# A change to a kernel

A Trainium2 kernel in raw Bass. Each change is traced through the code before it is run; then its result is given, and at the end why.

## The inputs

From the reference program:

~~~python
kernel_name = 'mk_conv_attn_hybrid_d2_conv_nchw128_12ba79'
~~~

The reference program's inputs, by name, type and shape:

~~~text
x: float32 [4, 128, 64, 64]
L0_conv_norm_w: float32 [128]
L0_conv_norm_b: float32 [128]
L0_conv_Wq: float32 [128, 128]
L0_conv_bq: float32 [128]
L0_conv_Wk: float32 [128, 128]
L0_conv_bk: float32 [128]
L0_conv_Wv: float32 [128, 128]
L0_conv_bv: float32 [128]
L0_conv_Wo: float32 [128, 128]
L0_conv_bo: float32 [128]
L1_attn_Wq: float32 [128, 128]
L1_attn_bq: float32 [128]
L1_attn_Wk: float32 [128, 128]
L1_attn_bk: float32 [128]
L1_attn_Wv: float32 [128, 128]
L1_attn_bv: float32 [128]
L1_ffn_router_w: float32 [128, 8]
L1_ffn_router_b: float32 [8]
L1_ffn_expert_w: float32 [8, 128, 128]
L1_ffn_expert_b: float32 [8, 128]
~~~

## The kernel

This version passes the check below. Parts that the changes do not touch are left out, as marked.

~~~python
import concourse.bass as bass
from concourse import mybir
from contextlib import ExitStack
def conv_attn_hybrid_kernel(nc, x, norm_w, norm_b, wq, bq, wk, bk, wv, bv_rows, wo, bo,
                            l1_wqT, l1_bq, l1_wkvT, l1_bkv_rows, router_w, router_b_rows,
                            expert_w, expert_b9, c_ident, c_center, c_mean, c_group, c_sel, c_lower,
                            c_edges, out):
    fp32, bf16, fp16, i32 = mybir.dt.float32, mybir.dt.bfloat16, mybir.dt.float16, mybir.dt.int32
    ALU = mybir.AluOpType
    ACT = mybir.ActivationFunctionType
    AX = mybir.AxisListType
    B, C, N = x.shape
    P = 128
    T = 512
    NCH = N // T
    NALL = B * NCH
    KT = N // P
    KG = 1024
    NG = N // KG
    SLOTS = (T // P) * NG
    HQ = 256
    UNIT = 8
    DELAY = 4
    PV_START = 11
    SIDE_START = 27
    IMG = NCH * SLOTS
    LEAD = 3
    RP, RH = 5, 3
    E = router_w.shape[1]
    GPARTS = 3
    GROW = 32
    GROWS = GPARTS * GROW
    NB = N // 256
    GN_EPS = LN_EPS = 1e-5
    XHAT_MAX = float(4 * N) ** 0.5
    TOP = 32768.0
    PTOP = 16384.0
    RSQRT_SEED = float(0x5F3759DF)
    RSQRT_STEPS = 16
    SETUP_STEPS = 26
    PREP_STEPS = NCH + 23
    GATE_STEPS = 15
    LAG = 4
    GATE_STEP = 8
    KEY_LEAD, QUERY_LEAD = 2, 3
    VALUE_SLOT, STAT_SLOT, GROUP_SLOT, NORM_SLOT = 5, 3, 5, 7
    ctx = ExitStack()
    with ctx:
        def sb(name, shape, dt=fp32):
            return ctx.enter_context(nc.sbuf_tensor(name, shape, dt))
        def pb(name, shape):
            return ctx.enter_context(nc.psum_tensor(name, shape, fp32))
        def sem(name):
            return ctx.enter_context(nc.semaphore(name))
# ... lines 55 to 58 left out
        lower = sb("lower", [P, E * E])
# ... lines 60 to 99 left out
        xt = [sb(f"xt{k}", [P, T]) for k in range(2)]
        y = sb("y", [P, T])
        tsum, nmean, tsq, noff = ([sb(f"{n}{k}", [P, 4]) for k in range(2)] for n in ("tsum", "nmean", "tsq", "noff"))
# ... lines 103 to 109 left out
        t1 = sb("t1", [P, 2, T])
        lg, ex, em, gt, gr = (sb(n, [P, 4, E]) for n in ("lg", "ex", "em", "gt", "gr"))
        lm, es, er = (sb(n, [P, 4]) for n in ("lm", "es", "er"))
        rank = sb("rank", [P, 4, E])
        gparts = sb("gparts", [P, 4, P], bf16)
        gT = sb("gT", [P, T], bf16)
        zg = sb("zg", [P, 2, T])
        osb = zg[:, 0, :]
        ob = sb("ob", [P, T])
        above, equal = (ob[:, i * 4 * E * E:(i + 1) * 4 * E * E].rearrange("p (a n) -> p a n", a=4) for i in range(2))
        psS = pb("psS", [P, 2, KG])
        psO = pb("psO", [P, T])
        ps0 = pb("ps0", [P, T])
        ps1 = pb("ps1", [P, T])
        ps2 = pb("ps2", [P, T])
# ... lines 125 to 132 left out
        q_made, q_high, q_low = sem("q_made"), sem("q_high"), sem("q_low")
# ... lines 134 to 139 left out
        pv_done, heads_copied, layer0_out = (sem(n) for n in ("pv_done", "heads_copied", "layer0_out"))
        tokens_turned, summed, mean_made, squared, rsqrt_step, offset_made, scaled, norm_turned, normed = (
            [sem(f"{n}{k}") for k in range(2)] for n in
            ("tokens_turned", "summed", "mean_made", "squared", "rsqrt_step", "offset_made", "scaled", "norm_turned",
             "normed"))
        l1_q_made, l1_q_stored, l1_kv_made, l1_kv_stored, edges_masked, block_summed, window_added, window_cleared = (
            sem(n) for n in ("l1_q_made", "l1_q_stored", "l1_kv_made", "l1_kv_stored", "edges_masked",
                             "block_summed", "window_added", "window_cleared"))
        window_scaled, attended, t1_ready, logits_made, gate_step, exps_made = (
            sem(n) for n in ("window_scaled", "attended", "t1_ready", "logits_made", "gate_step", "exps_made"))
        gates_turned, gates_stored, gate_spread, gated, expert_done, result_ready, stored = (
            sem(n) for n in ("gates_turned", "gates_stored", "gate_spread", "gated", "expert_done",
                             "result_ready", "stored"))
        block = ctx.enter_context(nc.Block())
# ... lines 154 to 161 left out
        CONSTS = 16 * (len(early) + len(late))
        def first_slot(n):
            return LEAD + SLOTS * n
        def side_slot(n):
            return first_slot(n) + SIDE_START - SLOTS
        SCORE_AT = {first_slot(n) + i: (n, i) for n in range(NALL) for i in range(SLOTS)}
        KEY_AT = {first_slot(NCH * b) - KEY_LEAD + g: (b, g) for b in range(B) for g in range(NG)}
        QUERY_AT = {first_slot(n) - QUERY_LEAD: n for n in range(NALL)}
        VALUE_AT = {first_slot(NCH * b) + VALUE_SLOT + 2 * g: (b, g) for b in range(B) for g in range(NG)}
        PV_AT = {first_slot(n) + PV_START + UNIT * u + s: (n, u, s)
                 for n in range(NALL) for u in range(2) for s in range(UNIT)}
        SIDE_AT = {side_slot(n) + j: (n, j) for n in range(1, NALL + 4) for j in range(SLOTS)}
        RESIDUAL_AT = {first_slot(n) + SIDE_START - 2: n for n in range(NALL)}
        END = side_slot(NALL + 3) + 2
        LOAD_AT = {first_slot(NCH * (b - 1) + t) + (-1 if t else 8): (b, t) for b in range(1, B) for t in range(NCH)}
        STAT_AT = {first_slot(NCH * (b - 1) + t) + (STAT_SLOT if t else 12): (b, t) for b in range(1, B) for t in range(NCH)}
        GROUP_AT = {first_slot(NCH * b - 1) + GROUP_SLOT: b for b in range(1, B)}
        NORM_AT = {first_slot(NCH * b - 1) + NORM_SLOT + t: (b, t) for b in range(1, B) for t in range(NCH)}
        RING = [("group", 0)]
# ... lines 181 to 189 left out
        TURN = {job: r for r, job in enumerate(RING)}
        def bank(kind, i):
            return psS[:, TURN[kind, i] % 2, :]
        def has(n, lag):
            return lag <= n < NALL + lag
        def attend_step(n):
            return 1 if n == NALL + 1 else 13
        def ln1(n, j, after):
            if has(n, 2) and j == attend_step(n) + after:
                return n - 2
            if has(n, 3) and j + SLOTS == attend_step(n - 1) + after:
                return n - 3
            return None
        @block.sync
        def _(sp):
            def load_x(b, t):
                if b:
                    sp.wait_ge(q_made, NCH * (b - 1) + t + 1)
                    sp.wait_ge(v_made, NG * (b - 1) + t // 2 + 1)
                tile = slice(t * T, (t + 1) * T)
                sp.dma_start(h[:, tile], x[bass.ds(b, 1), :, tile].rearrange("a c n -> (a c) n")).then_inc(x_loaded[t], 16)
            def load_residual(n):
                if n >= 2:
                    sp.wait_ge(t1_ready, n - 1)
                c = n % NCH
                sp.dma_start(tt[:, n % 2, :], x[bass.ds(n // NCH, 1), :, c * T:(c + 1) * T].rearrange("a c n -> (a c) n")
                             ).then_inc(residual_loaded, 16)
            def store(m):
                sp.wait_ge(result_ready, m + 1)
                c = m % NCH
                sp.dma_start(out[bass.ds(m // NCH, 1), :, c * T:(c + 1) * T].rearrange("a c n -> (a c) n"),
                             ob[:, :]).then_inc(stored, 16)
            def turn(n, i):
                u, g = i // UNIT, i % NG
                k = SLOTS * n + i
                if i % UNIT == 0 and n:
                    sp.wait_ge(pv_done, UNIT * (2 * (n - 1) + u + 1))
                sp.wait_ge(low_split, k + 1)
                at = (i // NG) % 2 * P
                sp.dma_start_transpose(turned_p[:, u, g, :, at:at + P],
                                       split[:, k % RH, :, :].rearrange("p a n -> p (a n)")).then_inc(turned[k % RH], 16)
            for t in range(NCH):
                load_x(0, t)
            for dst, src in early:
                sp.dma_start(dst, src).then_inc(consts_loaded, 16)
            sp.wait_ge(setup_step, SETUP_STEPS)
            for slot in range(END):
                if slot - DELAY in SCORE_AT:
                    turn(*SCORE_AT[slot - DELAY])
                if slot in LOAD_AT:
                    load_x(*LOAD_AT[slot])
                if slot in SIDE_AT:
                    n, j = SIDE_AT[slot]
                    if j == 1 and has(n, 4):
                        store(n - 4)
                if slot in RESIDUAL_AT:
                    load_residual(RESIDUAL_AT[slot])
            sp.wait_ge(stored, 16 * NALL)
        def rsqrt_seed(eng, s, step, base, k):
            eng.tensor_scalar(s[1].bitcast(i32), s[0].bitcast(i32), 1, None, ALU.logical_shift_right).then_inc(step, 1)
            eng.wait_ge(step, base + k + 1)
            eng.tensor_scalar(s[3].bitcast(i32), s[1].bitcast(i32), -1.0, RSQRT_SEED, ALU.mult, ALU.add).then_inc(step, 1)
            eng.tensor_scalar(s[0], s[0], -0.5, None, ALU.mult).then_inc(step, 1)
            return k + 3
        def rsqrt_newton(eng, s, step, base, k, halves):
            for _ in range(3):
# ... lines 256 to 259 left out
                eng.wait_ge(step, base + k + 2)
                eng.tensor_tensor(s[1], s[2], halves, ALU.add).then_inc(step, 1)
                eng.wait_ge(step, base + k + 3)
                eng.tensor_tensor(s[3], s[3], s[1], ALU.mult).then_inc(step, 1)
# ... lines 264 to 266 left out
        def _(pool):
            nc.gpsimd.memset(ones, 1.0).then_inc(consts_made, 1)
            nc.gpsimd.memset(halves[:, :], 1.5).then_inc(consts_made, 1)
            nc.gpsimd.memset(sel[:, :, :], 0.0).then_inc(consts_made, 1)
            nc.gpsimd.memset(eb_s[:, :], 0.0).then_inc(consts_made, 1)
            def ln_mean(k, m):
                pool.wait_ge(summed[k], m + 1)
                nc.gpsimd.tensor_scalar(nmean[k][:, :], tsum[k][:, :], -1.0 / C, None, ALU.mult).then_inc(mean_made[k], 1)
            def ln_rsqrt(k, m):
                s = [rsm[k][:, i, :] for i in range(4)]
                assert rsqrt_newton(nc.gpsimd, s, rsqrt_step[k], RSQRT_STEPS * m, 4, halves[:, :]) == RSQRT_STEPS
                pool.wait_ge(rsqrt_step[k], RSQRT_STEPS * m + RSQRT_STEPS)
                nc.gpsimd.tensor_tensor(noff[k][:, :], nmean[k][:, :], s[3], ALU.mult).then_inc(offset_made[k], 1)
            def mask_edges(m):
                pool.wait_ge(l1_kv_stored, 2 * m + 2)
                for s in (0, 1):
                    last = nc.gpsimd.tensor_tensor(v3[:, :, 2 * s, :], v3[:, :, 1, :],
                                                   edges[:, s, :].unsqueeze(2).to_broadcast([P, 4, P]), ALU.mult)
                last.then_inc(edges_masked, 1)
            def side(n, j):
                if ln1(n, j, 1) is not None:
                    ln_mean(1, ln1(n, j, 1))
                if ln1(n, j, 3) is not None:
                    ln_rsqrt(1, ln1(n, j, 3))
                if has(n, 1):
                    if j == 1:
                        ln_mean(0, n - 1)
                    if j == 3:
                        ln_rsqrt(0, n - 1)
                    if j == 9:
                        mask_edges(n - 1)
            pool.wait_ge(consts_loaded, CONSTS)
            pool.wait_ge(consts_made, 6)
            for slot in range(END):
                if slot in SIDE_AT:
                    side(*SIDE_AT[slot])
        @block.scalar
        def _(act):
            for dst, src in late:
                act.dma_start(dst, src).then_inc(consts_loaded, 16)
            act.wait_ge(consts_loaded, CONSTS)
            act.wait_ge(consts_made, 4)
            nc.scalar.activation(sel[0:E * GPARTS, :, :].rearrange("p a n -> p (a n)"), self32, ACT.Copy).then_inc(consts_made, 1)
            nc.scalar.activation(identb[:, :], ident[:, :], ACT.Copy).then_inc(consts_made, 1)
            nc.scalar.activation(cabs, cols[:, 0:4], ACT.Abs).then_inc(abs_made, 1)
            for i, src in enumerate((wq_s, wk_s)):
                nc.scalar.activation(wabs[:, i, :], src[:, :], ACT.Abs).then_inc(abs_made, 1)
            act.wait_ge(setup_step, 3)
            nc.scalar.activation(wabs[:, 2, :], wvo_s[:, :], ACT.Abs).then_inc(abs_made, 1)
            act.wait_ge(setup_step, SETUP_STEPS)
            def normalise(b, t):
                if t == 0:
                    act.wait_ge(prep_step, PREP_STEPS * b + PREP_STEPS)
                tile = h[:, t * T:(t + 1) * T]
                nc.scalar.activation(tile, tile, ACT.Identity, bias=gsm[:, 6:7], scale=gsm[:, 5:6]).then_inc(h_ready, 1)
            def key_high(b, g):
                i = NG * b + g
                act.wait_ge(k_made, i + 1)
                nc.scalar.activation(kh[:, g * KG:(g + 1) * KG], bank("keys", i), ACT.Identity, bias=bk_c).then_inc(k_high, 1)
            def query_high(n):
                act.wait_ge(q_made, n + 1)
                nc.scalar.activation(qh[:, n % 2, :], ps1[:, :], ACT.Identity, bias=bq_c).then_inc(q_high, 1)
            def value_high(b, g):
                i = NG * b + g
                act.wait_ge(v_made, i + 1)
                nc.scalar.activation(vh[:, 8 * g:8 * g + 8, :], bank("values", i).rearrange("p (a n) -> p a n", a=8),
                                     ACT.Copy).then_inc(v_high, 1)
            def part_scales(n, i):
                t = (SLOTS * n + i) // NG
                act.wait_ge(max_joined, t + 1)
                nc.scalar.activation(rescale[:, t % 2, :], nb[:, t % 2, :], ACT.Exp, scale=-1.0,
                                     bias=nbm[:, t % 2:t % 2 + 1]).then_inc(parts_scaled, 1)
            def exponentiate(n, i):
                k = SLOTS * n + i
                t, g = k // NG, k % NG
                act.wait_ge(max_taken, k + 1)
                if k >= RP:
                    act.wait_ge(low_split, k - RP + 1)
                nc.scalar.activation(probs[:, k % RP, :], bank("scores", k), ACT.Exp, scale=sc[:, :],
                                     bias=nb[:, t % 2, g:g + 1],
                                     accum_out=rowsum[:, t % 2, g:g + 1]).then_inc(probs_made, 1)
            def split_high(n, i):
                k = SLOTS * n + i
                t, g = k // NG, k % NG
                if g == 0:
                    act.wait_ge(weights_made, t + 1)
                if k >= RH:
                    act.wait_ge(turned[k % RH], 16 * (k // RH))
                nc.scalar.activation(split[:, k % RH, 0, :], probs[:, k % RP, :], ACT.Copy,
                                     scale=weight[:, t % 2, g:g + 1]).then_inc(high_split, 1)
            def copy_heads(n):
                act.wait_ge(pv_done, 2 * UNIT * (n + 1))
                if n >= 3:
                    act.wait_ge(expert_done, E * (n - 3) + E - 1)
                nc.scalar.activation(osb, psO[:, :], ACT.Identity, scale=vsc[:, :], bias=bo_c).then_inc(heads_copied, 1)
            def ln_sums(k, m):
                act.wait_ge(tokens_turned[k], m + 1)
                if m:
                    act.wait_ge(scaled[k], m)
                for u in range(4):
                    part = slice(u * P, (u + 1) * P)
                    last = nc.scalar.activation(xt[k][:, part], ps0[:, part], ACT.Copy, accum_out=tsum[k][:, u:u + 1])
                last.then_inc(summed[k], 1)
            def ln_squares(k, m):
                act.wait_ge(mean_made[k], m + 1)
                for u in range(4):
                    part = slice(u * P, (u + 1) * P)
                    last = nc.scalar.activation(y[:, part], xt[k][:, part], ACT.Square, bias=nmean[k][:, u:u + 1],
                                                accum_out=tsq[k][:, u:u + 1])
                last.then_inc(squared[k], 1)
            def ln_scale(k, m, dst):
                act.wait_ge(offset_made[k], m + 1)
                if k == 1 and m:
                    act.wait_ge(gated, E * m)
                for u in range(4):
                    part = slice(u * P, (u + 1) * P)
                    last = nc.scalar.activation(dst[:, part], xt[k][:, part], ACT.Identity, scale=rsm[k][:, 3, u:u + 1],
                                                bias=noff[k][:, u:u + 1])
                last.then_inc(scaled[k], 1)
            def ln_store(k, m, dst, src):
                act.wait_ge(norm_turned[k], m + 1)
                nc.scalar.activation(dst[:, :], src[:, :], ACT.Copy).then_inc(normed[k], 1)
            def l1_query(m):
                act.wait_ge(l1_q_made, m + 1)
                nc.scalar.activation(q1[:, m % 2, :], ps0[:, :], ACT.Identity, bias=bq1_c).then_inc(l1_q_stored, 1)
            def scale_window(m, tiles_added):
                act.wait_ge(window_added, 4 * tiles_added)
                at = (2 * (m % NCH) + 1) * P
                nc.scalar.activation(mcur[:, :, :].rearrange("p a n -> p (a n)"), mst[:, at:at + 2 * P], ACT.Copy,
                                     scale=float(C) ** -0.5).then_inc(window_scaled, 1)
            def exp_logits(m):
                act.wait_ge(gate_step, GATE_STEPS * m + 3)
                nc.scalar.activation(ex[:, :, :], em[:, :, :], ACT.Exp).then_inc(exps_made, 1)
            def store_gates(m):
                act.wait_ge(gates_turned, m + 1)
                nc.scalar.activation(gT[:, :], ps2[:, 0:T // 2].bitcast(bf16), ACT.Copy).then_inc(gates_stored, 1)
            def side(n, j):
                if has(n, 3):
                    if j == 2:
                        ln_scale(1, n - 3, z)
                    if j == 3:
                        ln_store(1, n - 3, z, ps2)
                    if j == 4:
                        exp_logits(n - 3)
                    if j == GATE_STEP - 1:
                        store_gates(n - 3)
                if has(n, 1):
                    if j == 1:
                        ln_sums(0, n - 1)
                    if j == 2:
                        ln_squares(0, n - 1)
                    if j == 5:
                        ln_scale(0, n - 1, y)
                    if j == 6:
                        ln_store(0, n - 1, y, ps0)
                    if j == 9:
                        l1_query(n - 1)
                if has(n, 2) and j == attend_step(n) - 1:
                    scale_window(n - 2, min(n, NALL))
                if ln1(n, j, 1) is not None:
                    ln_sums(1, ln1(n, j, 1))
                if ln1(n, j, 2) is not None:
                    ln_squares(1, ln1(n, j, 2))
            for t in range(NCH):
                normalise(0, t)
            for slot in range(END):
# ... lines 433 to 452 left out
        def _(dve):
# ... lines 454 to 456 left out
                def link(ins):
                    nonlocal k
                    ins.then_inc(setup_step, 1)
                    k += 1
                    dve.wait_ge(setup_step, k)
# ... lines 462 to 496 left out
            def clear_window(b):
                v.memset(mst[:, 0:2 * P], 0.0).then_inc(window_cleared, 1)
            def prep_chain(b, k0):
                def link(ins):
                    ins.then_inc(prep_step, 1)
                    link.k += 1
                    dve.wait_ge(prep_step, PREP_STEPS * b + link.k)
                link.k = k0
                return link
            def tile_statistics(b, t):
                dve.wait_ge(x_loaded[t], 16 * (b + 1))
                v.bn_stats(bstats[:, t, :], h[:, t * T:(t + 1) * T]).then_inc(prep_step, 1)
# ... lines 509 to 575 left out
            def residual(m):
                dve.wait_ge(heads_copied, m + 1)
                dve.wait_ge(residual_loaded, 16 * (m + 1))
                v.tensor_tensor(tt[:, m % 2, :], osb, tt[:, m % 2, :], ALU.add).then_inc(layer0_out, 1)
            def ln_seed(k, m):
                dve.wait_ge(squared[k], m + 1)
                s = [rsm[k][:, i, :] for i in range(4)]
                v.tensor_scalar(s[0], tsq[k][:, :], 1.0 / C, LN_EPS, ALU.mult, ALU.add).then_inc(rsqrt_step[k], 1)
                dve.wait_ge(rsqrt_step[k], RSQRT_STEPS * m + 1)
                rsqrt_seed(v, s, rsqrt_step[k], RSQRT_STEPS * m, 1)
# ... lines 586 to 592 left out
            def add_windows(m, i):
                dve.wait_ge(block_summed, 2 * m + i + 1)
                if i:
                    dve.wait_ge(window_added, 4 * m + 2)
                elif m % NCH == 0:
                    dve.wait_ge(window_cleared, m // NCH + 1)
                slot = (2 * (m % NCH) + i) * P
                have = mst[:, slot:slot + 2 * P]
                v.tensor_tensor(have, ps0[:, 0:2 * P], have, ALU.add).then_inc(window_added, 1)
                v.tensor_copy(mst[:, slot + 2 * P:slot + 3 * P], ps0[:, 2 * P:3 * P]).then_inc(window_added, 1)
            def l1_residual(m):
                dve.wait_ge(attended, m + 1)
                v.tensor_tensor(t1[:, m % 2, :], ps0[:, :], tt[:, m % 2, :], ALU.add).then_inc(t1_ready, 1)
            def gate_chain(m, k0):
                def link(ins):
                    ins.then_inc(gate_step, 1)
                    link.k += 1
                    dve.wait_ge(gate_step, GATE_STEPS * m + link.k)
                link.k = k0
                return link
            def gate_logits(m):
                dve.wait_ge(logits_made, m + 1)
                link = gate_chain(m, 0)
                link(v.tensor_tensor(lg[:, :, :], ps2[:, 0:4 * E].rearrange("p (a n) -> p a n", a=4),
                                     rb_s[:, :].unsqueeze(1).to_broadcast([P, 4, E]), ALU.add))
                link(v.tensor_reduce(lm[:, :].unsqueeze(2), lg[:, :, :], AX.X, ALU.max))
                v.tensor_tensor(em[:, :, :], lg[:, :, :], lm[:, :].unsqueeze(2).to_broadcast([P, 4, E]),
                                ALU.subtract).then_inc(gate_step, 1)
            def gate_ranks(m):
                if m:
                    dve.wait_ge(stored, 16 * m)
                link = gate_chain(m, 3)
                grid = [P, 4, E, E]
                other, own = lg[:, :, :].unsqueeze(2).to_broadcast(grid), lg[:, :, :].unsqueeze(3).to_broadcast(grid)
                v.tensor_tensor(above[:, :, :].rearrange("p a (e n) -> p a e n", e=E), other, own, ALU.is_gt)
                link(v.tensor_tensor(equal[:, :, :].rearrange("p a (e n) -> p a e n", e=E), other, own, ALU.is_equal))
                link(v.tensor_tensor(equal[:, :, :], equal[:, :, :],
                                     lower[:, :].unsqueeze(1).to_broadcast([P, 4, E * E]), ALU.mult))
                link(v.tensor_tensor(above[:, :, :], above[:, :, :], equal[:, :, :], ALU.add))
                v.tensor_reduce(rank[:, :, :].rearrange("p a n -> p (a n)").unsqueeze(2),
                                above[:, :, :].rearrange("p a (e n) -> p (a e) n", e=E), AX.X,
                                ALU.add).then_inc(gate_step, 1)
            def gate_weights(m):
                dve.wait_ge(exps_made, m + 1)
                dve.wait_ge(gate_step, GATE_STEPS * m + 7)
                link = gate_chain(m, 7)
                link(v.scalar_tensor_tensor(gt[:, :, :], rank[:, :, :], 1.5, ex[:, :, :], ALU.is_lt, ALU.mult))
                link(v.tensor_reduce(es[:, :].unsqueeze(2), gt[:, :, :], AX.X, ALU.add))
                link(v.reciprocal(er[:, :], es[:, :]))
                link(v.tensor_tensor(gt[:, :, :], gt[:, :, :], er[:, :].unsqueeze(2).to_broadcast([P, 4, E]), ALU.mult))
                part = [gparts[:, :, 0:GROWS].rearrange("p a (r n) -> p a r n", n=GROW)[:, :, :, q * E:(q + 1) * E]
                        for q in range(GPARTS)]
                thrice = [P, 4, GPARTS, E]
                link(v.tensor_copy(part[0], gt[:, :, :].unsqueeze(2).to_broadcast(thrice)))
                link(v.tensor_tensor(gr[:, :, :], gt[:, :, :], gparts[:, :, 0:E], ALU.subtract))
                link(v.tensor_copy(part[1], gr[:, :, :].unsqueeze(2).to_broadcast(thrice)))
                v.tensor_tensor(part[2], gr[:, :, :].unsqueeze(2).to_broadcast(thrice),
                                gparts[:, :, E:2 * E].unsqueeze(2).to_broadcast(thrice), ALU.subtract).then_inc(gate_step, 1)
                assert link.k + 1 == GATE_STEPS, link.k
            def gate_input(m, e):
                dve.wait_ge(gate_spread, E * m + e + 1)
                if e >= 2:
                    dve.wait_ge(expert_done, E * m + e - 1)
                v.tensor_tensor(zg[:, e % 2, :], ps2[:, :], z[:, :], ALU.mult).then_inc(gated, 1)
            def result(m):
                dve.wait_ge(expert_done, E * m + E)
                v.tensor_tensor(ob[:, :], ps1[:, :], t1[:, m % 2, :], ALU.add).then_inc(result_ready, 1)
            def side(n, j):
                if has(n, 3) and GATE_STEP <= j < GATE_STEP + E:
                    gate_input(n - 3, j - GATE_STEP)
                if has(n, 4) and j == 0:
                    result(n - 4)
                if has(n, 1):
                    if j == 0:
                        residual(n - 1)
                    if j == 3:
                        ln_seed(0, n - 1)
                    if j in (7, 8):
                        l1_keys_values(n - 1, j - 7)
                    if j in (10, 11):
                        add_windows(n - 1, j - 10)
                if has(n, 3):
                    if j == 4:
                        gate_logits(n - 3)
                    if j == 5:
                        gate_ranks(n - 3)
                    if j == 6:
                        gate_weights(n - 3)
                if has(n, 2) and j == attend_step(n):
                    l1_residual(n - 2)
                if ln1(n, j, 3) is not None:
                    ln_seed(1, ln1(n, j, 3))
            clear_window(0)
            for t in range(NCH):
                tile_statistics(0, t)
# ... lines 688 to 718 left out
        def _(pe):
# ... lines 720 to 750 left out
            def group_statistics(b):
                bank_free("group", b)
                pe.wait_ge(prep_step, PREP_STEPS * b + NCH + 2)
                mm(bank("group", b)[:, 0:2], group[:, :], chst[:, :], start=True, stop=True).then_inc(group_summed, 1)
# ... lines 755 to 762 left out
            def project_queries(n):
                c = n % NCH
                pe.wait_ge(h_ready, NCH * (n // NCH) + c + 1)
                if n > LAG:
                    pe.wait_ge(result_ready, n - LAG)
                mm(ps1[:, :], wq_s[:, :], h[:, c * T:(c + 1) * T], start=True, stop=True).then_inc(q_made, 1)
            def project_values(b, g):
                i = NG * b + g
                bank_free("values", i)
                for u in range(8):
                    at = g * KG + u * P
                    last = mm(bank("values", i)[:, u * P:(u + 1) * P], h[:, at:at + P], wvo_s[:, :], start=True, stop=True)
                last.then_inc(v_made, 1)
            def scores(n, i):
# ... lines 777 to 779 left out
                if i == 0:
                    pe.wait_ge(q_low, n + 1)
                if n % NCH == 0 and i < NG:
                    pe.wait_ge(k_low, NG * (n // NCH) + g + 1)
# ... lines 784 to 809 left out
            def turn_tokens(k, m, src, ready):
                pe.wait_ge(ready, m + 1)
                if k == 0 and m >= 2:
                    pe.wait_ge(summed[1], m - 1)
                for u in range(4):
                    last = nc.tensor.transpose(ps0[:, u * P:(u + 1) * P], src[:, u * P:(u + 1) * P], ident[:, :])
                last.then_inc(tokens_turned[k], 1)
            def turn_norm(k, m, src, dst):
                pe.wait_ge(scaled[k], m + 1)
                if k == 1 and m:
                    pe.wait_ge(gated, E * m)
                for u in range(4):
                    last = nc.tensor.transpose(dst[:, u * P:(u + 1) * P], src[:, u * P:(u + 1) * P], ident[:, :])
                last.then_inc(norm_turned[k], 1)
            def l1_queries(m):
                pe.wait_ge(l1_kv_stored, 2 * m + 2)
                mm(ps0[:, :], wq1_s[:, :], y[:, :], start=True, stop=True).then_inc(l1_q_made, 1)
# ... lines 827 to 834 left out
            def l1_block(m, i):
                pe.wait_ge(edges_masked, m + 1)
                pe.wait_ge(l1_q_stored, m + 1)
                if i:
                    pe.wait_ge(window_added, 4 * m + 2)
                for u in range(2):
                    last = mm(ps0[:, 0:3 * P], k3[:, 2 * i + u, :],
                              v3[:, 2 * i + u, :, :].rearrange("p a n -> p (a n)"), start=(u == 0), stop=(u == 1))
                last.then_inc(block_summed, 1)
            def l1_attend(m):
                pe.wait_ge(window_scaled, m + 1)
                pe.wait_ge(l1_q_stored, m + 1)
                for i in range(2):
                    last = mm(ps0[:, 2 * i * P:2 * (i + 1) * P], mcur[:, i, :], q1[:, m % 2, 2 * i * P:2 * (i + 1) * P],
                              start=True, stop=True)
                last.then_inc(attended, 1)
            def router(m):
                pe.wait_ge(normed[1], m + 1)
                for u in range(4):
                    last = mm(ps2[:, u * E:(u + 1) * E], z[:, u * P:(u + 1) * P], rw_s[:, :], start=True, stop=True)
                last.then_inc(logits_made, 1)
            def turn_gates(m):
                pe.wait_ge(gate_step, GATE_STEPS * m + GATE_STEPS)
                dst = ps2[:, 0:T // 2].bitcast(bf16)
                for u in range(4):
                    last = nc.tensor.transpose(dst[:, u * P:(u + 1) * P], gparts[:, u, :], identb[:, :])
                last.then_inc(gates_turned, 1)
            def expert_bias(m):
                pe.wait_ge(gates_stored, m + 1)
                pe.wait_ge(q_low, min(m + LAG + 1, NALL))
                mm(ps1[:, :], eb_s[:, :], gT[:, :], start=True, stop=False)
            def spread_gate(m, e):
                if e:
                    pe.wait_ge(gated, E * m + e)
                mm(ps2[:, :], sel[:, e, :], gT[:, :], start=True, stop=True).then_inc(gate_spread, 1)
            def expert(m, e):
                pe.wait_ge(gated, E * m + e + 1)
                mm(ps1[:, :], ew_s[:, e, :], zg[:, e % 2, :], start=False, stop=(e == E - 1)).then_inc(expert_done, 1)
            def side(n, j):
                if has(n, 4) and j == 0:
                    expert(n - 4, E - 1)
                if has(n, 3):
                    if j == 3:
                        turn_norm(1, n - 3, z, ps2)
                    if j == 4:
                        router(n - 3)
                    if j == GATE_STEP - 1:
                        turn_gates(n - 3)
                    if j == GATE_STEP:
                        expert_bias(n - 3)
                    if GATE_STEP <= j < GATE_STEP + E:
                        spread_gate(n - 3, j - GATE_STEP)
                    if GATE_STEP < j < GATE_STEP + E:
                        expert(n - 3, j - GATE_STEP - 1)
                if has(n, 1):
                    if j == 1:
                        turn_tokens(0, n - 1, tt[:, (n - 1) % 2, :], layer0_out)
                    if j == 6:
                        turn_norm(0, n - 1, y, ps0)
                    if j in (7, 8):
                        l1_keys_values(n - 1, j - 7)
                    if j == 9:
                        l1_queries(n - 1)
                    if j in (10, 11):
                        l1_block(n - 1, j - 10)
                if has(n, 2) and j == attend_step(n):
                    l1_attend(n - 2)
                if ln1(n, j, 1) is not None:
                    turn_tokens(1, ln1(n, j, 1), t1[:, ln1(n, j, 1) % 2, :], t1_ready)
            group_statistics(0)
            for slot in range(END):
                if slot in SCORE_AT:
# ... lines 907 to 919 left out
def kernel(**inputs):
# ... lines 921 to 923 left out
    def arr(name):
        return np.ascontiguousarray(inputs[name])
    def col(name):
        return arr(name).reshape(-1, 1)
    def rows(a, n=128):
        return np.ascontiguousarray(np.broadcast_to(a.reshape(1, -1), (n, a.size)))
# ... lines 930 to 939 left out
    lower = np.zeros((e, e), f)
    for i in range(e):
        for part in range(3):
# ... lines 943 to 948 left out
    arrays = {
# ... lines 950 to 960 left out
        "expert_b9": np.tile(np.concatenate([np.tile(arr("L1_ffn_expert_b"), (3, 1)), np.zeros((8, 128), f)]), (3, 1)),
# ... lines 962 to 966 left out
    args = [nc.dram_tensor(n, a.shape, mybir.dt.float32, kind="ExternalInput").ap() for n, a in arrays.items()]
    args.append(nc.dram_tensor("out", (b, c, hh * ww), mybir.dt.float32, kind="ExternalOutput").ap())
# ... lines 969 to 972 left out
~~~

## The check

Each version is built for the chip and then run in the instruction-level simulator with its race detector on. The run must end, and the outputs must be finite and agree with the reference within bounds. A version can fail by a data race, a semaphore race, a deadlock, NaN or inf, wrong values, a read of memory that it has not written, or a refusal by the build. The simulator fills memory that was never written with NaN and refuses most reads of bytes that still belong to an earlier tile. The race detector takes semaphore waits and drains, with what follows from them, as order. Queue order serves between TensorE's matmuls and transposes, except in the row-tile case below; on another engine it does not order a compute instruction's write after an earlier compute instruction's read, whatever the distance. It also counts as data races, when nothing orders them, two engines on one PSUM bank and 32-partition quadrant, reads included; two matmuls from different row tiles of one tiling mode into one bank and quadrant; and two Pool instructions in which different Q7 cores both read or both write the same 16 partitions, the cores being counted from each operand's start partition. A wait on an engine's compute instruction covers its earlier compute instructions. Most reads of SBUF or PSUM bytes last written under another tensor's name are refused, padding included.

## Change 1, to the kernel above

~~~diff
--- before.py
+++ after.py
@@ -24,7 +24,7 @@
     PV_START = 11
     SIDE_START = 27
     IMG = NCH * SLOTS
-    LEAD = 3
+    LEAD = 6
     RP, RH = 5, 3
     E = router_w.shape[1]
     GPARTS = 3
@@ -39,11 +39,9 @@
     RSQRT_STEPS = 16
     SETUP_STEPS = 26
     PREP_STEPS = NCH + 23
-    GATE_STEPS = 15
-    LAG = 4
-    GATE_STEP = 8
-    KEY_LEAD, QUERY_LEAD = 2, 3
-    VALUE_SLOT, STAT_SLOT, GROUP_SLOT, NORM_SLOT = 5, 3, 5, 7
+    GATE_STEPS = 7
+    KEY_LEAD, QUERY_LEAD = 2, 6
+    VALUE_SLOT, STAT_SLOT, GROUP_SLOT, NORM_SLOT = 5, 1, 3, 5
     ctx = ExitStack()
     with ctx:
         def sb(name, shape, dt=fp32):
@@ -116,7 +114,7 @@
         zg = sb("zg", [P, 2, T])
         osb = zg[:, 0, :]
         ob = sb("ob", [P, T])
-        above, equal = (ob[:, i * 4 * E * E:(i + 1) * 4 * E * E].rearrange("p (a n) -> p a n", a=4) for i in range(2))
+        above, equal = (y[:, i * 4 * E * E:(i + 1) * 4 * E * E].rearrange("p (a n) -> p a n", a=4) for i in range(2))
         psS = pb("psS", [P, 2, KG])
         psO = pb("psO", [P, T])
         ps0 = pb("ps0", [P, T])
@@ -147,6 +145,8 @@
                              "block_summed", "window_added", "window_cleared"))
         window_scaled, attended, t1_ready, logits_made, gate_step, exps_made = (
             sem(n) for n in ("window_scaled", "attended", "t1_ready", "logits_made", "gate_step", "exps_made"))
+        compared, tie_step, tied, weighed, part_step, parted = (
+            sem(n) for n in ("compared", "tie_step", "tied", "weighed", "part_step", "parted"))
         gates_turned, gates_stored, gate_spread, gated, expert_done, result_ready, stored = (
             sem(n) for n in ("gates_turned", "gates_stored", "gate_spread", "gated", "expert_done",
                              "result_ready", "stored"))
@@ -172,8 +172,8 @@
                  for n in range(NALL) for u in range(2) for s in range(UNIT)}
         SIDE_AT = {side_slot(n) + j: (n, j) for n in range(1, NALL + 4) for j in range(SLOTS)}
         RESIDUAL_AT = {first_slot(n) + SIDE_START - 2: n for n in range(NALL)}
-        END = side_slot(NALL + 3) + 2
-        LOAD_AT = {first_slot(NCH * (b - 1) + t) + (-1 if t else 8): (b, t) for b in range(1, B) for t in range(NCH)}
+        END = side_slot(NALL + 3) + 11
+        LOAD_AT = {first_slot(NCH * (b - 1) + t) + (-4 if t else 8): (b, t) for b in range(1, B) for t in range(NCH)}
         STAT_AT = {first_slot(NCH * (b - 1) + t) + (STAT_SLOT if t else 12): (b, t) for b in range(1, B) for t in range(NCH)}
         GROUP_AT = {first_slot(NCH * b - 1) + GROUP_SLOT: b for b in range(1, B)}
         NORM_AT = {first_slot(NCH * b - 1) + NORM_SLOT + t: (b, t) for b in range(1, B) for t in range(NCH)}
@@ -192,14 +192,6 @@
             return psS[:, TURN[kind, i] % 2, :]
         def has(n, lag):
             return lag <= n < NALL + lag
-        def attend_step(n):
-            return 1 if n == NALL + 1 else 13
-        def ln1(n, j, after):
-            if has(n, 2) and j == attend_step(n) + after:
-                return n - 2
-            if has(n, 3) and j + SLOTS == attend_step(n - 1) + after:
-                return n - 3
-            return None
         @block.sync
         def _(sp):
             def load_x(b, t):
@@ -240,7 +232,7 @@
                     load_x(*LOAD_AT[slot])
                 if slot in SIDE_AT:
                     n, j = SIDE_AT[slot]
-                    if j == 1 and has(n, 4):
+                    if j == 10 and has(n, 4):
                         store(n - 4)
                 if slot in RESIDUAL_AT:
                     load_residual(RESIDUAL_AT[slot])
@@ -283,11 +275,29 @@
                     last = nc.gpsimd.tensor_tensor(v3[:, :, 2 * s, :], v3[:, :, 1, :],
                                                    edges[:, s, :].unsqueeze(2).to_broadcast([P, 4, P]), ALU.mult)
                 last.then_inc(edges_masked, 1)
+            def break_ties(m):
+                pool.wait_ge(compared, m + 1)
+                nc.gpsimd.tensor_tensor(equal[:, :, :], equal[:, :, :],
+                                        lower[:, :].unsqueeze(1).to_broadcast([P, 4, E * E]), ALU.mult).then_inc(tie_step, 1)
+                pool.wait_ge(tie_step, m + 1)
+                nc.gpsimd.tensor_tensor(above[:, :, :], above[:, :, :], equal[:, :, :], ALU.add).then_inc(tied, 1)
+            def gate_parts(m):
+                pool.wait_ge(weighed, m + 1)
+                if m:
+                    pool.wait_ge(gates_turned, m)
+                part = [gparts[:, :, 0:GROWS].rearrange("p a (r n) -> p a r n", n=GROW)[:, :, :, q * E:(q + 1) * E]
+                        for q in range(GPARTS)]
+                thrice = [P, 4, GPARTS, E]
+                nc.gpsimd.tensor_copy(part[0], gt[:, :, :].unsqueeze(2).to_broadcast(thrice)).then_inc(part_step, 1)
+                pool.wait_ge(part_step, 3 * m + 1)
+                nc.gpsimd.tensor_tensor(gr[:, :, :], gt[:, :, :], gparts[:, :, 0:E], ALU.subtract).then_inc(part_step, 1)
+                pool.wait_ge(part_step, 3 * m + 2)
+                nc.gpsimd.tensor_copy(part[1], gr[:, :, :].unsqueeze(2).to_broadcast(thrice)).then_inc(part_step, 1)
+                pool.wait_ge(part_step, 3 * m + 3)
+                nc.gpsimd.tensor_tensor(part[2], gr[:, :, :].unsqueeze(2).to_broadcast(thrice),
+                                        gparts[:, :, E:2 * E].unsqueeze(2).to_broadcast(thrice),
+                                        ALU.subtract).then_inc(parted, 1)
             def side(n, j):
-                if ln1(n, j, 1) is not None:
-                    ln_mean(1, ln1(n, j, 1))
-                if ln1(n, j, 3) is not None:
-                    ln_rsqrt(1, ln1(n, j, 3))
                 if has(n, 1):
                     if j == 1:
                         ln_mean(0, n - 1)
@@ -295,6 +305,15 @@
                         ln_rsqrt(0, n - 1)
                     if j == 9:
                         mask_edges(n - 1)
+                if has(n, 2) and j == 15:
+                    ln_mean(1, n - 2)
+                if has(n, 3):
+                    if j == 5:
+                        ln_rsqrt(1, n - 3)
+                    if j == 11:
+                        break_ties(n - 3)
+                    if j == 13:
+                        gate_parts(n - 3)
             pool.wait_ge(consts_loaded, CONSTS)
             pool.wait_ge(consts_made, 6)
             for slot in range(END):
@@ -356,8 +375,8 @@
                                      scale=weight[:, t % 2, g:g + 1]).then_inc(high_split, 1)
             def copy_heads(n):
                 act.wait_ge(pv_done, 2 * UNIT * (n + 1))
-                if n >= 3:
-                    act.wait_ge(expert_done, E * (n - 3) + E - 1)
+                if n >= 4:
+                    act.wait_ge(expert_done, E * (n - 4) + E - 1)
                 nc.scalar.activation(osb, psO[:, :], ACT.Identity, scale=vsc[:, :], bias=bo_c).then_inc(heads_copied, 1)
             def ln_sums(k, m):
                 act.wait_ge(tokens_turned[k], m + 1)
@@ -367,11 +386,13 @@
                     part = slice(u * P, (u + 1) * P)
                     last = nc.scalar.activation(xt[k][:, part], ps0[:, part], ACT.Copy, accum_out=tsum[k][:, u:u + 1])
                 last.then_inc(summed[k], 1)
-            def ln_squares(k, m):
+            def ln_squares(k, m, dst):
                 act.wait_ge(mean_made[k], m + 1)
+                if k == 1 and m >= 2:
+                    act.wait_ge(stored, 16 * (m - 1))
                 for u in range(4):
                     part = slice(u * P, (u + 1) * P)
-                    last = nc.scalar.activation(y[:, part], xt[k][:, part], ACT.Square, bias=nmean[k][:, u:u + 1],
+                    last = nc.scalar.activation(dst[:, part], xt[k][:, part], ACT.Square, bias=nmean[k][:, u:u + 1],
                                                 accum_out=tsq[k][:, u:u + 1])
                 last.then_inc(squared[k], 1)
             def ln_scale(k, m, dst):
@@ -401,32 +422,33 @@
                 act.wait_ge(gates_turned, m + 1)
                 nc.scalar.activation(gT[:, :], ps2[:, 0:T // 2].bitcast(bf16), ACT.Copy).then_inc(gates_stored, 1)
             def side(n, j):
-                if has(n, 3):
-                    if j == 2:
-                        ln_scale(1, n - 3, z)
-                    if j == 3:
-                        ln_store(1, n - 3, z, ps2)
-                    if j == 4:
-                        exp_logits(n - 3)
-                    if j == GATE_STEP - 1:
-                        store_gates(n - 3)
                 if has(n, 1):
                     if j == 1:
                         ln_sums(0, n - 1)
                     if j == 2:
-                        ln_squares(0, n - 1)
+                        ln_squares(0, n - 1, y)
                     if j == 5:
                         ln_scale(0, n - 1, y)
                     if j == 6:
                         ln_store(0, n - 1, y, ps0)
                     if j == 9:
                         l1_query(n - 1)
-                if has(n, 2) and j == attend_step(n) - 1:
-                    scale_window(n - 2, min(n, NALL))
-                if ln1(n, j, 1) is not None:
-                    ln_sums(1, ln1(n, j, 1))
-                if ln1(n, j, 2) is not None:
-                    ln_squares(1, ln1(n, j, 2))
+                if has(n, 2):
+                    if j == 12:
+                        scale_window(n - 2, min(n, NALL))
+                    if j == 14:
+                        ln_sums(1, n - 2)
+                if has(n, 3):
+                    if j == 3:
+                        ln_squares(1, n - 3, ob)
+                    if j == 8:
+                        ln_scale(1, n - 3, z)
+                    if j == 9:
+                        ln_store(1, n - 3, z, ps2)
+                    if j == 10:
+                        exp_logits(n - 3)
+                    if j == 14:
+                        store_gates(n - 3)
             for t in range(NCH):
                 normalise(0, t)
             for slot in range(END):
@@ -618,53 +640,47 @@
                 link(v.tensor_reduce(lm[:, :].unsqueeze(2), lg[:, :, :], AX.X, ALU.max))
                 v.tensor_tensor(em[:, :, :], lg[:, :, :], lm[:, :].unsqueeze(2).to_broadcast([P, 4, E]),
                                 ALU.subtract).then_inc(gate_step, 1)
-            def gate_ranks(m):
-                if m:
-                    dve.wait_ge(stored, 16 * m)
-                link = gate_chain(m, 3)
+            def gate_compare(m):
+                dve.wait_ge(l1_q_made, min(m + 3, NALL))
                 grid = [P, 4, E, E]
                 other, own = lg[:, :, :].unsqueeze(2).to_broadcast(grid), lg[:, :, :].unsqueeze(3).to_broadcast(grid)
                 v.tensor_tensor(above[:, :, :].rearrange("p a (e n) -> p a e n", e=E), other, own, ALU.is_gt)
-                link(v.tensor_tensor(equal[:, :, :].rearrange("p a (e n) -> p a e n", e=E), other, own, ALU.is_equal))
-                link(v.tensor_tensor(equal[:, :, :], equal[:, :, :],
-                                     lower[:, :].unsqueeze(1).to_broadcast([P, 4, E * E]), ALU.mult))
-                link(v.tensor_tensor(above[:, :, :], above[:, :, :], equal[:, :, :], ALU.add))
-                v.tensor_reduce(rank[:, :, :].rearrange("p a n -> p (a n)").unsqueeze(2),
-                                above[:, :, :].rearrange("p a (e n) -> p (a e) n", e=E), AX.X,
-                                ALU.add).then_inc(gate_step, 1)
+                v.tensor_tensor(equal[:, :, :].rearrange("p a (e n) -> p a e n", e=E), other, own,
+                                ALU.is_equal).then_inc(compared, 1)
             def gate_weights(m):
+                dve.wait_ge(tied, m + 1)
+                link = gate_chain(m, 3)
+                link(v.tensor_reduce(rank[:, :, :].rearrange("p a n -> p (a n)").unsqueeze(2),
+                                     above[:, :, :].rearrange("p a (e n) -> p (a e) n", e=E), AX.X, ALU.add))
                 dve.wait_ge(exps_made, m + 1)
-                dve.wait_ge(gate_step, GATE_STEPS * m + 7)
-                link = gate_chain(m, 7)
                 link(v.scalar_tensor_tensor(gt[:, :, :], rank[:, :, :], 1.5, ex[:, :, :], ALU.is_lt, ALU.mult))
                 link(v.tensor_reduce(es[:, :].unsqueeze(2), gt[:, :, :], AX.X, ALU.add))
                 link(v.reciprocal(er[:, :], es[:, :]))
-                link(v.tensor_tensor(gt[:, :, :], gt[:, :, :], er[:, :].unsqueeze(2).to_broadcast([P, 4, E]), ALU.mult))
-                part = [gparts[:, :, 0:GROWS].rearrange("p a (r n) -> p a r n", n=GROW)[:, :, :, q * E:(q + 1) * E]
-                        for q in range(GPARTS)]
-                thrice = [P, 4, GPARTS, E]
-                link(v.tensor_copy(part[0], gt[:, :, :].unsqueeze(2).to_broadcast(thrice)))
-                link(v.tensor_tensor(gr[:, :, :], gt[:, :, :], gparts[:, :, 0:E], ALU.subtract))
-                link(v.tensor_copy(part[1], gr[:, :, :].unsqueeze(2).to_broadcast(thrice)))
-                v.tensor_tensor(part[2], gr[:, :, :].unsqueeze(2).to_broadcast(thrice),
-                                gparts[:, :, E:2 * E].unsqueeze(2).to_broadcast(thrice), ALU.subtract).then_inc(gate_step, 1)
-                assert link.k + 1 == GATE_STEPS, link.k
+                v.tensor_tensor(gt[:, :, :], gt[:, :, :], er[:, :].unsqueeze(2).to_broadcast([P, 4, E]),
+                                ALU.mult).then_inc(weighed, 1)
+                assert link.k == GATE_STEPS, link.k
             def gate_input(m, e):
                 dve.wait_ge(gate_spread, E * m + e + 1)
+                if e == 0:
+                    dve.wait_ge(layer0_out, min(m + 4, NALL))
                 if e >= 2:
                     dve.wait_ge(expert_done, E * m + e - 1)
                 v.tensor_tensor(zg[:, e % 2, :], ps2[:, :], z[:, :], ALU.mult).then_inc(gated, 1)
             def result(m):
                 dve.wait_ge(expert_done, E * m + E)
+                dve.wait_ge(squared[1], min(m + 2, NALL))
+                if m:
+                    dve.wait_ge(stored, 16 * m)
                 v.tensor_tensor(ob[:, :], ps1[:, :], t1[:, m % 2, :], ALU.add).then_inc(result_ready, 1)
             def side(n, j):
-                if has(n, 3) and GATE_STEP <= j < GATE_STEP + E:
-                    gate_input(n - 3, j - GATE_STEP)
-                if has(n, 4) and j == 0:
-                    result(n - 4)
+                if has(n, 1) and j == 0:
+                    residual(n - 1)
+                if has(n, 4):
+                    if j < E:
+                        gate_input(n - 4, j)
+                    if j == 9:
+                        result(n - 4)
                 if has(n, 1):
-                    if j == 0:
-                        residual(n - 1)
                     if j == 3:
                         ln_seed(0, n - 1)
                     if j in (7, 8):
@@ -672,16 +688,16 @@
                     if j in (10, 11):
                         add_windows(n - 1, j - 10)
                 if has(n, 3):
-                    if j == 4:
+                    if j == 5:
+                        ln_seed(1, n - 3)
+                    if j == 10:
                         gate_logits(n - 3)
-                    if j == 5:
-                        gate_ranks(n - 3)
-                    if j == 6:
+                    if j == 11:
+                        gate_compare(n - 3)
+                    if j == 12:
                         gate_weights(n - 3)
-                if has(n, 2) and j == attend_step(n):
+                if has(n, 2) and j == 13:
                     l1_residual(n - 2)
-                if ln1(n, j, 3) is not None:
-                    ln_seed(1, ln1(n, j, 3))
             clear_window(0)
             for t in range(NCH):
                 tile_statistics(0, t)
@@ -763,8 +779,8 @@
             def project_queries(n):
                 c = n % NCH
                 pe.wait_ge(h_ready, NCH * (n // NCH) + c + 1)
-                if n > LAG:
-                    pe.wait_ge(result_ready, n - LAG)
+                if n >= 6:
+                    pe.wait_ge(result_ready, n - 5)
                 mm(ps1[:, :], wq_s[:, :], h[:, c * T:(c + 1) * T], start=True, stop=True).then_inc(q_made, 1)
             def project_values(b, g):
                 i = NG * b + g
@@ -854,14 +870,14 @@
                     last = mm(ps2[:, u * E:(u + 1) * E], z[:, u * P:(u + 1) * P], rw_s[:, :], start=True, stop=True)
                 last.then_inc(logits_made, 1)
             def turn_gates(m):
-                pe.wait_ge(gate_step, GATE_STEPS * m + GATE_STEPS)
+                pe.wait_ge(parted, m + 1)
                 dst = ps2[:, 0:T // 2].bitcast(bf16)
                 for u in range(4):
                     last = nc.tensor.transpose(dst[:, u * P:(u + 1) * P], gparts[:, u, :], identb[:, :])
                 last.then_inc(gates_turned, 1)
             def expert_bias(m):
                 pe.wait_ge(gates_stored, m + 1)
-                pe.wait_ge(q_low, min(m + LAG + 1, NALL))
+                pe.wait_ge(q_low, min(m + 6, NALL))
                 mm(ps1[:, :], eb_s[:, :], gT[:, :], start=True, stop=False)
             def spread_gate(m, e):
                 if e:
@@ -871,21 +887,20 @@
                 pe.wait_ge(gated, E * m + e + 1)
                 mm(ps1[:, :], ew_s[:, e, :], zg[:, e % 2, :], start=False, stop=(e == E - 1)).then_inc(expert_done, 1)
             def side(n, j):
-                if has(n, 4) and j == 0:
-                    expert(n - 4, E - 1)
+                if has(n, 4):
+                    if j == 0:
+                        expert_bias(n - 4)
+                    if j < E:
+                        spread_gate(n - 4, j)
+                    if 1 <= j <= E:
+                        expert(n - 4, j - 1)
                 if has(n, 3):
-                    if j == 3:
+                    if j == 9:
                         turn_norm(1, n - 3, z, ps2)
-                    if j == 4:
+                    if j == 10:
                         router(n - 3)
-                    if j == GATE_STEP - 1:
+                    if j == 14:
                         turn_gates(n - 3)
-                    if j == GATE_STEP:
-                        expert_bias(n - 3)
-                    if GATE_STEP <= j < GATE_STEP + E:
-                        spread_gate(n - 3, j - GATE_STEP)
-                    if GATE_STEP < j < GATE_STEP + E:
-                        expert(n - 3, j - GATE_STEP - 1)
                 if has(n, 1):
                     if j == 1:
                         turn_tokens(0, n - 1, tt[:, (n - 1) % 2, :], layer0_out)
@@ -897,10 +912,11 @@
                         l1_queries(n - 1)
                     if j in (10, 11):
                         l1_block(n - 1, j - 10)
-                if has(n, 2) and j == attend_step(n):
-                    l1_attend(n - 2)
-                if ln1(n, j, 1) is not None:
-                    turn_tokens(1, ln1(n, j, 1), t1[:, ln1(n, j, 1) % 2, :], t1_ready)
+                if has(n, 2):
+                    if j == 13:
+                        l1_attend(n - 2)
+                    if j == 14:
+                        turn_tokens(1, n - 2, t1[:, n % 2, :], t1_ready)
             group_statistics(0)
             for slot in range(END):
                 if slot in SCORE_AT:
~~~

### Trace

1. Hunks, in order.
 - Constants: `LEAD` 6, `QUERY_LEAD` 6, `GATE_STEPS` 7; `LAG` and `GATE_STEP` removed; `STAT_SLOT`, `GROUP_SLOT`, `NORM_SLOT` 1, 3, 5.
 - `above`, `equal` move from `ob` to `y`; six semaphores are added.
 - `END` becomes +11, `LOAD_AT` -4; `attend_step` and `ln1` go; `store` moves to j 10.
 - Pool gains `break_ties` (`y`) and `gate_parts` (`gt`, `gr`, `gparts`), with a new side table.
 - ACT: `copy_heads` waits on tile n-4; `ln_squares(1)` writes `ob`; new slots.
 - DVE: `gate_compare`, a shorter `gate_weights`, and waits in `gate_input` and `result`.
 - PE: waits for `ps1`, `parted`; experts move to j 0..8 of block m+4.

2. Sizes. `GROW` 32 equals 3E+8 rows of `expert_b9`, so E is 8. `UNIT` 8 twice gives SLOTS 16, NG 4, NCH 8. `above` and `equal` take 256 columns each, and `y` has 512. Side (n,j) runs at first_slot(n)+11+j. `END` admits j up to 10 for n = NALL+3, so `result` (j 9) and `store` (j 10) run.

3. `y`. `gate_compare(m)` at (n,11), n=m+3, writes it after `dve.wait_ge(l1_q_made, min(m + 3, NALL))`, that is count n, so the `l1_queries(n-1)` read is done and earlier PE reads are covered. Does the next `ln_squares(0)` at (n+1,2) overwrite `above` too early? It waits `mean_made[0]`, raised by Pool at (n+1,1), after `gate_parts(n-3)` at (n,13), which waited `weighed`, raised after DVE's reduce of `above`. That chain covers both the Pool accesses and the DVE read. In the tail no LN0 writes `y`; `tied` and the link after the reduce order the next compare.

4. `break_ties`. `compared` follows both compares; `tie_step` separates the write of `equal` from its read. `lower` is a constant behind `pool.wait_ge(consts_loaded, CONSTS)`. All operands start at partition 0, so each Q7 core keeps its partitions, and none is in PSUM, which the Trainium skill's GPSIMD page forbids to Pool.

5. `gate_parts`. For m=0, waits 1, 2, 3 on `part_step` follow the three increments; for m=1 they are 4, 5, 6. `gr` is rewritten at m+1 after the `part[2]` read: `gates_turned` m+1 came from PE after `parted`, which closes it, and the PE read of `gparts` likewise. Is `gt` rewritten by DVE while Pool reads it? `gate_weights(m+1)` waits `tied` m+2, raised by a Pool instruction after `gate_parts(m)`. The spare `gparts` columns are filled in the left-out setup; the change leaves that alone.

6. `gate_step`. `gate_logits` raises 1, 2, 3; links in `gate_weights` reach 4, 5, 6, 7, and the assert wants 7. Next tile starts at 7(m+1). `exp_logits` waits 7m+3. `weighed` carries the last multiply, so `er` is also free when `tied` returns. `lg` read by the compare is covered by `tied` through `compared`.

7. `ob`. Order: result(m-2) at (n-1,9), store(m-2), then `ln_squares(1,m)` at (n,3) with n=m+3, then result(m-1) at (n,9). Squares wait `stored` 16(m-1), which is store(m-2). result(m-1) waits `squared[1]` m+1, which covers squares(m). result(0) waits 2, so squares 0 and 1 are both past; last, min gives NALL. Can a partial DMA count satisfy a wait? result(m) waits 16m before store(m), so one store is in flight.

8. `osb` is `zg[:, 0, :]`. `copy_heads(n)` waits `expert_done` 8(n-4)+7, so expert 6, the last reader of slot 0, is past. `gate_input(m,0)` waits `layer0_out` m+4, the residual issued just before it on DVE at (m+4,0). In the tail, m=NALL-3, no residual follows; `gate_spread` comes from PE after expert(m-1,7), closing both halves of `zg`.

9. `ps1`. project_queries(k) is at first_slot(k-1)+10; the preceding expert group is tile k-6, with result at first_slot(k-2)+20. `pe.wait_ge(result_ready, n - 5)` is that result. `expert_bias(m)` at first_slot(m+4)+11 waits `q_low` m+6, so query m+5, made one slot earlier, has been consumed. Is that a deadlock? It would be if DVE issued `query_low` after `gate_input(m,0)` in the next slot. The calling loop and `query_low` are left out; the printed lines do not establish its lag, so no failure can be claimed.

10. `ps2`. `turn_norm(1,m)` waits `gated` 8m, the whole previous tile, which ends at j 7. Router waits `normed[1]`; `turn_gates` waits `parted`, which follows DVE's read of the logits; `expert_bias` waits `gates_stored` before `spread_gate(m,0)`. `z` is rewritten under the same `gated` wait.

11. `ps0` and LN1. `turn_tokens(0,m)` waits `summed[1]` m-1, tile m-2, whose `ln_sums` is at (m,14). `l1_attend` waits `window_scaled`, hence all windows of block n. `xt[1]`, `tsum` and `nmean` are reused after `scaled[1]`, and `scaled` follows `offset_made`; `squared` covers the previous scale for `rsm`.

12. `t1`. l1_residual(m+2) at (m+4,13) overwrites what result(m) read at (m+4,9), same engine, so a wait is needed. `gate_logits` at (m+4,10) raises `gate_step` after result, and its link waits for it; that wait covers result. At n = NALL+1, where no windows are added, `gate_logits(NALL-2)` still runs, so the tail closes too.

13. `h`. query 8(b-1)+t is at first_slot-6, load at -4 and stat at +1; t=0 stays at 8 and 12. Load waits `q_made` and `v_made` (g=0 at +5). For the last tile: group +3, normalise +5 to +12, query of the next image at +10 needing tile 0 (+5), keys from +14. `qh` n%2: q_made of n follows scores(n-2) on PE. `bank_free` and the ring loop are left out.

14. Side cycles. At j 10: PE router needs ACT j 9, which needs PE j 9; DVE `add_windows` needs `l1_block` after router; `exp_logits` needs DVE. At j 12 DVE waits `tied`; Pool's earlier work there is `mask_edges`. At j 14 PE `turn_gates` needs Pool j 13, which needs DVE j 12, while ACT's `ln_sums` needs only PE. Every printed wait points to an earlier or same-slot producer with a consistent order.

15. Weighing. No printed access is left unordered. The riskiest new access is the gate scratch in `y`, closed by `l1_q_made` before and by `mean_made[0]` behind `gate_parts` after. What remains is the one-slot margin of step 9, hidden in left-out lines. Forecast: the version should pass.

Verdict before the run: it passes the check (chance of passing: 79 in 100).

### Result

The version passed the check. It also gave the right result on a Trainium2 chip.

## Why change 1 passed

A near version failed with a data race:

~~~text
RaceCondition: Single-core race (core 0)
WRITE(ob) without proper synchronization with prior op READ(ob) that updates stored to 496, but this WRITE only waited on stored >= 480. The prior op is SDMA packets on HWDGE queue of SP (qSPDynamicHW) engines 0,1,2,3,4,5,6,7,8,9,10,11,12,13,14,15 (#616 on engine 0).
Prior Instruction I-1352 :  SP DMACopy wait:S[result_ready]>=31 out=[dt.float32@out_set+1575936:[[4096, 128], [1, 512]]] in=[dt.float32@ob_set:[[512, 128], [1, 512]]] queue=qSPDynamicHW mode=Copy oob_is_err=True cce_op=AluOpType.bypass single_packet=False ant_dge_precooked=True  update:S[stored]+=16
[cut]
~~~

From that version to this one:

~~~diff
--- before.py
+++ after.py
@@ -670,4 +670,6 @@
                 dve.wait_ge(expert_done, E * m + E)
                 dve.wait_ge(squared[1], min(m + 2, NALL))
+                if m:
+                    dve.wait_ge(stored, 16 * m)
                 v.tensor_tensor(ob[:, :], ps1[:, :], t1[:, m % 2, :], ALU.add).then_inc(result_ready, 1)
             def side(n, j):
~~~

The tightest place is `ob`, which now holds both the LN1 squares and the result that SP stores.

`result(m)` must follow store m-1, so it needs `stored` at 16·m. Most tiles get that indirectly: `dve.wait_ge(squared[1], min(m + 2, NALL))` covers the squares of tile m+1, and `ln_squares(1, m+1)` itself waited for `stored` 16·m. At the last tile `min` clips. The squares covered are then those of tile NALL-1, which waited only for 16·(NALL-2).

The near version's message shows this gap. The earlier DMA waits `result_ready` 31, so it is the store of tile 30, and it raises `stored` to 496 = 16·31. The unsafe write to `ob` had waited only for 480 = 16·30. It is the write of `result(31)`, likely, since the writing instruction is cut; this fits NALL = 32.

The passing version's `dve.wait_ge(stored, 16 * m)` asks for 496 there. The deciding rule is the check's, which counts a wait or what follows from it as order; the Trainium skill's DMA page likewise gives the full completion count as proof that a transfer is done. The simulator's race does not show the chip failing: the near version on a chip is not run.

The trace in hindsight. The forecast was right. Step 7 decided the place the near version exposes: it found "result(m) waits 16m before store(m)" and checked that `min` gives NALL at the end. It did not separate the two waits, so it missed that `squared[1]` already brings `stored` 16·m for every tile but the last. Step 15 ranked the scratch in `y` as riskiest, not `ob`. Step 9 rested on the left-out calling loop and `query_low`, step 13 left out `bank_free` and the ring, and step 5 left the spare `gparts` columns to setup. The passing run settles the deadlock doubt of step 9 for this build.

To carry over. When a buffer's reuse is ordered through a wait on another engine, with a count clipped by `min`, recompute the last tile: the clipped count can cover one store fewer than the write needs.
